# New placement of the ranked node tiles, with the shared SBUF arena laid out again around larger row buffers

A Trainium2 kernel in raw Bass, reviewed for correctness before it was run.

## The reference

~~~python
import numpy as np
import jax
import jax.numpy as jnp
def _softmax(x, axis=-1):
    return jax.nn.softmax(x, axis=axis)
def _gelu(x):
    return jax.nn.gelu(x, approximate=True)
def _silu(x):
    return jax.nn.silu(x)
def _sigmoid(x):
    return jax.nn.sigmoid(x)
def _layernorm(x, axis=-1, eps=1e-05):
    m = jnp.mean(x, axis=axis, keepdims=True)
    v = jnp.var(x, axis=axis, keepdims=True)
    return (x - m) / jnp.sqrt(v + eps)
def _scatter_add(tgt, idx, src, axis=0):
    return tgt.at[idx].add(src)
def _segment_sum(src, seg, n):
    return jax.ops.segment_sum(src, seg, n)
kernel_name = 'mk_adj_preln_d4_adj_r2_58a23c'
def setup_inputs(seed: int=0):
    np.random.seed(seed)
    _w = jnp.asarray
    def _rec_inputs():
        import jax
        import jax.numpy as jnp
        _gk = jax.random.key(seed)
        x = -0.000929 + 1 * jax.random.normal(jax.random.fold_in(_gk, 1), (8, 2048, 64), jnp.float32)
        _a = jax.random.bernoulli(jax.random.fold_in(_gk, 2), 0.000976562, (2048, 2048))
        _a = jnp.logical_or(_a, jnp.swapaxes(_a, -1, -2))
        _a = jnp.logical_or(_a, jnp.eye(2048, dtype=bool))
        adj = _a.astype(jnp.int32)
        return (x, adj)
    x, adj = _rec_inputs()
    def _L0_gnn_setup():
        import jax, jax.numpy as jnp
        import numpy as np
        ALPHA = 0.2
        BN_EPS = 1e-05
        NEG_INF = -9000000000000000.0
        key = jax.random.key(seed)
        k1, k2, k3, k4 = jax.random.split(key, 4)
        B, N, Fin, Fout = (4, 2048, 64, 64)
        h = jax.random.normal(k1, (B, N, Fin), dtype=jnp.float32)
        adj = jax.random.randint(k2, (N, N), 0, 2, dtype=jnp.int32)
        gain = 1.414
        bW = gain * np.sqrt(6.0 / (Fin + Fout))
        W = jax.random.uniform(k3, (Fin, Fout), dtype=jnp.float32, minval=-bW, maxval=bW)
        ba = gain * np.sqrt(6.0 / (2 * Fout + 1))
        a = jax.random.uniform(k4, (2 * Fout, 1), dtype=jnp.float32, minval=-ba, maxval=ba)
        gamma = jnp.ones((N,), dtype=jnp.float32)
        beta = jnp.zeros((N,), dtype=jnp.float32)
        return {'h': h, 'adj': adj, 'W': W, 'a': a, 'gamma': gamma, 'beta': beta}
    _L0_gnn_all = _L0_gnn_setup()
    _L0_gnn_in = {k: v for k, v in _L0_gnn_all.items() if k in ('W', 'a', 'gamma', 'beta')}
    del _L0_gnn_all
    def _L1_gnn_setup():
        import jax, jax.numpy as jnp
        import numpy as np
        NEG = -1e+16
        LN_EPS = 1e-05
        def _gat_layer(h, mask, b):
            scores = jnp.einsum('...nd,...md->...nm', h, h)
            scores = jnp.where(mask, scores, NEG)
            attn = jax.nn.softmax(scores, axis=-1)
            return jnp.einsum('...nm,...md->...nd', attn, h) + b
        key = jax.random.key(seed)
        ks = jax.random.split(key, 6)
        B, N, C, H, D = (8, 1024, 64, 4, 64)
        x = jax.random.normal(ks[0], (B, N, C), dtype=jnp.float32)
        graph = jax.random.randint(ks[1], (N, N), 0, 2, dtype=jnp.int32)
        bnd_h = float(np.sqrt(6.0 / (C + D)))
        Wh = jax.random.uniform(ks[2], (H, D, C), jnp.float32, -bnd_h, bnd_h)
        bh = jnp.zeros((H, D), jnp.float32)
        bnd_o = float(np.sqrt(6.0 / (H * D + D)))
        Wo = jax.random.uniform(ks[3], (D, H * D), jnp.float32, -bnd_o, bnd_o)
        bo = jnp.zeros((D,), jnp.float32)
        gamma = jnp.ones((D,), jnp.float32)
        beta = jnp.zeros((D,), jnp.float32)
        return {'x': x, 'graph': graph, 'Wh': Wh, 'bh': bh, 'Wo': Wo, 'bo': bo, 'gamma': gamma, 'beta': beta}
    _L1_gnn_all = _L1_gnn_setup()
    _L1_gnn_in = {k: v for k, v in _L1_gnn_all.items() if k in ('Wh', 'bh', 'Wo', 'bo', 'gamma', 'beta')}
    del _L1_gnn_all
    def _L2_gnn_setup():
        import jax, jax.numpy as jnp
        import numpy as np
        B, N, C_IN, C_OUT = (8, 2048, 64, 64)
        NEG_INF = -9000000000000000.0
        LEAKY_SLOPE = 0.01
        key = jax.random.key(seed)
        kx, ka, kw, kq, kk = jax.random.split(key, 5)
        X = jax.random.normal(kx, (B, N, C_IN), dtype=jnp.float32)
        A = jax.random.randint(ka, (N, N), 0, 2, dtype=jnp.int32)
        def xavier(k, shape):
            fan_in, fan_out = shape
            bound = 1.414 * np.sqrt(6.0 / (fan_in + fan_out))
            return jax.random.uniform(k, shape, jnp.float32, -bound, bound)
        weight = xavier(kw, (C_IN, C_OUT))
        query = xavier(kq, (C_IN, C_OUT))
        key_p = xavier(kk, (C_IN, C_OUT))
        return {'X': X, 'A': A, 'weight': weight, 'query': query, 'key_p': key_p}
    _L2_gnn_all = _L2_gnn_setup()
    _L2_gnn_in = {k: v for k, v in _L2_gnn_all.items() if k in ('weight', 'query', 'key_p')}
    del _L2_gnn_all
    def _L3_gnn_setup():
        import jax, jax.numpy as jnp
        import numpy as np
        ALPHA = 0.2
        MASK_VAL = -9000000000000000.0
        B, N, FIN, FOUT = (8, 1024, 64, 64)
        key = jax.random.key(seed)
        k1, k2, k3, k4 = jax.random.split(key, 4)
        x = jax.random.normal(k1, (B, N, FIN), dtype=jnp.float32)
        adj = jax.random.randint(k2, (N, N), 0, 2, dtype=jnp.int32)
        W = jax.random.normal(k3, (FOUT, FIN), dtype=jnp.float32) * 0.1
        a = jax.random.normal(k4, (2 * FOUT, 1), dtype=jnp.float32) * 0.1
        return {'x': x, 'adj': adj, 'W': W, 'a': a}
    _L3_gnn_all = _L3_gnn_setup()
    _L3_gnn_in = {k: v for k, v in _L3_gnn_all.items() if k in ('W', 'a')}
    del _L3_gnn_all
    return {'x': x, 'adj': adj, 'L0_gnn_W': _L0_gnn_in['W'], 'L0_gnn_a': _L0_gnn_in['a'], 'L0_gnn_gamma': _L0_gnn_in['gamma'], 'L0_gnn_beta': _L0_gnn_in['beta'], 'L1_gnn_Wh': _L1_gnn_in['Wh'], 'L1_gnn_bh': _L1_gnn_in['bh'], 'L1_gnn_Wo': _L1_gnn_in['Wo'], 'L1_gnn_bo': _L1_gnn_in['bo'], 'L1_gnn_gamma': _L1_gnn_in['gamma'], 'L1_gnn_beta': _L1_gnn_in['beta'], 'L2_gnn_weight': _L2_gnn_in['weight'], 'L2_gnn_query': _L2_gnn_in['query'], 'L2_gnn_key_p': _L2_gnn_in['key_p'], 'L3_gnn_W': _L3_gnn_in['W'], 'L3_gnn_a': _L3_gnn_in['a']}
def reference(x, adj, L0_gnn_W, L0_gnn_a, L0_gnn_gamma, L0_gnn_beta, L1_gnn_Wh, L1_gnn_bh, L1_gnn_Wo, L1_gnn_bo, L1_gnn_gamma, L1_gnn_beta, L2_gnn_weight, L2_gnn_query, L2_gnn_key_p, L3_gnn_W, L3_gnn_a):
    import jax
    import jax.numpy as jnp
    def _L0_gnn_ref(h, adj, W, a, gamma, beta):
        import jax, jax.numpy as jnp
        import numpy as np
        ALPHA = 0.2
        BN_EPS = 1e-05
        NEG_INF = -9000000000000000.0
        N = adj.shape[0]
        Fout = W.shape[1]
        dk = jnp.asarray(N, h.dtype) ** 0.5
        Wh = jnp.einsum('bnf,fo->bno', h, W)
        Wh1 = Wh @ a[:Fout]
        Wh2 = Wh @ a[Fout:]
        e = (Wh1 + jnp.swapaxes(Wh2, 1, 2)) / dk
        e = jax.nn.leaky_relu(e, negative_slope=ALPHA)
        scores = jnp.where(adj[None] > 0, e, NEG_INF)
        attention = jax.nn.softmax(scores, axis=2)
        h_prime = jnp.einsum('bij,bjo->bio', attention, Wh)
        mean = h_prime.mean(axis=(0, 2), keepdims=True)
        var = h_prime.var(axis=(0, 2), keepdims=True)
        h_prime = gamma[None, :, None] * (h_prime - mean) * jax.lax.rsqrt(var + BN_EPS) + beta[None, :, None]
        out = h_prime + h
        return jax.nn.elu(out)
    def _L1_gnn_ref(x, graph, Wh, bh, Wo, bo, gamma, beta):
        import jax, jax.numpy as jnp
        import numpy as np
        NEG = -1e+16
        LN_EPS = 1e-05
        def _gat_layer(h, mask, b):
            scores = jnp.einsum('...nd,...md->...nm', h, h)
            scores = jnp.where(mask, scores, NEG)
            attn = jax.nn.softmax(scores, axis=-1)
            return jnp.einsum('...nm,...md->...nd', attn, h) + b
        B, N, C = x.shape
        H, D, _ = Wh.shape
        mask = graph + jnp.eye(N, dtype=graph.dtype) > 0
        h = jnp.einsum('bnc,hdc->bhnd', x, Wh)
        out_h = _gat_layer(h, mask[None, None], bh[None, :, None, :])
        cat = jnp.transpose(out_h, (0, 2, 1, 3)).reshape(B, N, H * D)
        z = jax.nn.leaky_relu(cat, negative_slope=0.2)
        h2 = jnp.einsum('bnk,dk->bnd', z, Wo)
        out2 = _gat_layer(h2, mask[None], bo)
        z2 = jax.nn.leaky_relu(out2, negative_slope=0.2)
        mu = jnp.mean(z2, axis=-1, keepdims=True)
        var = jnp.mean(jnp.square(z2 - mu), axis=-1, keepdims=True)
        out = (z2 - mu) * jax.lax.rsqrt(var + LN_EPS) * gamma + beta
        return out
    def _L2_gnn_ref(X, A, weight, query, key_p):
        import jax, jax.numpy as jnp
        import numpy as np
        B, N, C_IN, C_OUT = (8, 2048, 64, 64)
        NEG_INF = -9000000000000000.0
        LEAKY_SLOPE = 0.01
        n = X.shape[1]
        idx = jnp.arange(n)
        adj = A.at[idx, idx].set(1)
        out = jnp.einsum('bni,io->bno', X, weight)
        q = jnp.einsum('bni,io->bno', X, query)
        k = jnp.einsum('bni,io->bno', X, key_p)
        att = jnp.einsum('bnd,bmd->bnm', q, k)
        att = jax.nn.leaky_relu(att, LEAKY_SLOPE)
        att = jnp.where(adj[None, :, :] > 0, att, NEG_INF)
        att = jax.nn.softmax(att, axis=-1)
        return jnp.einsum('bnm,bmo->bno', att, out)
    def _L3_gnn_ref(x, adj, W, a):
        import jax, jax.numpy as jnp
        import numpy as np
        ALPHA = 0.2
        MASK_VAL = -9000000000000000.0
        B, N, FIN, FOUT = (8, 1024, 64, 64)
        h = jnp.einsum('bnf,of->bno', x, W)
        f_out = h.shape[-1]
        a1 = a[:f_out, 0]
        a2 = a[f_out:, 0]
        e_i = h @ a1
        e_j = h @ a2
        e = jax.nn.leaky_relu(e_i[:, :, None] + e_j[:, None, :], negative_slope=ALPHA)
        e = jnp.where(adj[None, :, :] > 0, e, MASK_VAL)
        attention = jax.nn.softmax(e, axis=2)
        h_prime = jnp.einsum('bij,bjo->bio', attention, h)
        return jax.nn.relu(h_prime)
    h = jnp.maximum(_layernorm(x, axis=-1), 0.0)
    x = x + _L0_gnn_ref(h, adj, L0_gnn_W, L0_gnn_a, L0_gnn_gamma, L0_gnn_beta)
    h = jnp.maximum(_layernorm(x, axis=-1), 0.0)
    x = x + _L1_gnn_ref(h, adj, L1_gnn_Wh, L1_gnn_bh, L1_gnn_Wo, L1_gnn_bo, L1_gnn_gamma, L1_gnn_beta)
    h = jnp.maximum(_layernorm(x, axis=-1), 0.0)
    x = x + _L2_gnn_ref(h, adj, L2_gnn_weight, L2_gnn_query, L2_gnn_key_p)
    h = jnp.maximum(_layernorm(x, axis=-1), 0.0)
    x = x + _L3_gnn_ref(h, adj, L3_gnn_W, L3_gnn_a)
    return x
_drawn_inputs = setup_inputs
def setup_inputs(seed=0):
    import zlib
    import numpy as np
    out = dict(_drawn_inputs(seed))
    spreads = {'L0_gnn_gamma': (1.0, 0.2),
     'L0_gnn_beta': (0.0, 0.1),
     'L1_gnn_bh': (0.0, 0.1),
     'L1_gnn_bo': (0.0, 0.1),
     'L1_gnn_gamma': (1.0, 0.2),
     'L1_gnn_beta': (0.0, 0.1)}
    factors = {'L0_gnn_a': 8.0, 'L3_gnn_a': 4.889}
    for name, (base, spread) in spreads.items():
        noise = np.random.default_rng([zlib.crc32(name.encode()), seed]).standard_normal(out[name].shape)
        drawn = base * np.exp(spread * noise) if base else spread * noise
        out[name] = jnp.asarray(drawn.astype(out[name].dtype))
    for name, factor in factors.items():
        out[name] = (out[name] * factor).astype(out[name].dtype)
    return out
~~~

## The kernel before

This version passed the check below.

Parts that the change does not touch are left out, as marked.

~~~python
import concourse.bass as bass
from concourse import mybir
from contextlib import ExitStack
F32 = mybir.dt.float32
F16 = mybir.dt.float16
I32 = mybir.dt.int32
ALU = mybir.AluOpType
ACT = mybir.ActivationFunctionType
AX = mybir.AxisListType
P = 128
B, N, D = 8, 2048, 64
NT = N // P
E = B * D
HEADS = 4
EPS = 1e-5
NEG = -9e15
DK = float(N) ** 0.5
NL = 16
RW = D + 2
NI = 2 + 2 * NL + 1
BY_RANK = [13, 8, 7, 7, 6, 6, 5, 5, 5, 5, 4, 4, 4, 3, 3, 2]
PLACE_OF = [8, 4, 5, 6, 7, 9, 10, 11, 12, 13, 14, 15, 3, 2, 1, 0]
SLOTS = [BY_RANK[PLACE_OF.index(t)] for t in range(NT)]
NU = 5
UNITS = [dict(heads=1, w=RW, slope=0.2, factor=1.0 / DK, add=True),
         dict(heads=HEADS, w=D, slope=None, factor=1.0, add=False),
         dict(heads=1, w=D, slope=None, factor=1.0, add=False),
         dict(heads=1, w=D, slope=0.01, factor=1.0, add=False),
         dict(heads=1, w=RW, slope=0.2, factor=1.0, add=True)]
NRB = 4
ROWBUF = [max(SLOTS[i::NRB]) * RW * B for i in range(NRB)]
AHEAD = 2
CHUNK = 6
NWB = 3
NSC = 3
NHR = 4
NPS = 4
JOB_AT = [0, NT, NT * (HEADS + 1), NT * (HEADS + 2), NT * (HEADS + 3)]
def job(u, t, h=0):
    return JOB_AT[u] + UNITS[u]["heads"] * t + h
def chunks(t):
    K = SLOTS[t]
    n = -(-K // CHUNK)
    return [(K * c // n, K * (c + 1) // n - K * c // n) for c in range(n)]
def act_part(u, n):
    return max(1, n // 4) if UNITS[u]["add"] else n // 3 if u in (1, 2) else n // 2
CHUNK_OF = {}
ACT_SIGNALS = {}
CHUNKS_BY, ACT_BY = [], []
def count_chunks():
    act = 0
    for u, un in enumerate(UNITS):
        for t in range(NT):
            if un["add"]:
                act += 1
            else:
                for h in range(un["heads"]):
                    for c, (_, n) in enumerate(chunks(t)):
                        CHUNK_OF[u, t, h, c] = len(CHUNK_OF)
                        act += act_part(u, n) > 0
                        ACT_SIGNALS[u, t, h, c] = act
            CHUNKS_BY.append(len(CHUNK_OF))
            ACT_BY.append(act)
count_chunks()
def last_chunk(u, t, h=0):
    return CHUNK_OF[u, t, h, len(chunks(t)) - 1]
TURN_OF = {(0, t): t for t in range(NT)}
for m in range(-1, NT + 10):
    for what, t in (("own", m + 1), ("next", m - 6)):
        if 0 <= t < NT:
            TURN_OF[what, t] = len(TURN_OF)
def gathered_by(g):
    return 16 * sum(SLOTS[i % NT] - 1 for i in range(g % NRB, g + 1, NRB))
def heads_job(j):
    return divmod(j, HEADS) if 0 <= j < NT * HEADS else None
H2 = -1
FAR_UNITS = ([dict(layer=0, keys=0, values=0, own=0, w=RW, slope=0.2, factor=1.0 / DK, add=True)]
             + [dict(layer=1, keys=h, values=h, own=h, w=D, slope=None, factor=1.0, add=False)
                for h in range(HEADS)]
             + [dict(layer=1, keys=H2, values=H2, own=None, w=D, slope=None, factor=1.0, add=False)]
             + [dict(layer=2, keys=0, values=1, own=2, w=D, slope=0.01, factor=1.0, add=False)]
             + [dict(layer=3, keys=0, values=0, own=0, w=RW, slope=0.2, factor=1.0, add=True)])
PROJ = [(1, RW), (HEADS, D), (3, D), (1, RW)]
BRANCHES = [[0], [1, 2, 3, 4, 5], [6], [7]]
NST, NOT = 4, 3
LAG = {0: 3, HEADS + 1: 4, HEADS + 2: 1}
PREP = 5
def stored_by(layer, slot):
    return 16 * len(range(slot, 4 * NT * (layer + 1), NST))
def far_steps(u):
    return NT + (LAG[u] + PREP - 1 if u in LAG else 5)
NV = 32
INFO_PARTS = [(0, 8), (8, 14), (14, NT)]
ROWS_ENDED = {5: [0], 6: [1], 7: [2], 8: [3], 9: [4, 5], 10: [6], 11: [7], 12: [8], 13: [9, 10], 14: [11],
              15: [12, 13, 14, 15]}
def program(nc, x, adj, L0_W, L0_a, L0_gamma, L0_beta, L1_Wh, L1_bh, L1_Wo, L1_bo, L1_gamma, L1_beta,
            L2_weight, L2_query, L2_key, L3_W, L3_a, out):
    xs = nc.dram_tensor("xs", (N, E), F32, kind="Internal").ap()
    info = nc.dram_tensor("info", (N, NI), F32, kind="Internal").ap()
    tabs = [nc.dram_tensor(f"tab{l}", (PROJ[l][0] * N, B * PROJ[l][1]), F32, kind="Internal").ap() for l in range(4)]
    h1_rows = nc.dram_tensor("h1_rows", (N, E), F32, kind="Internal").ap()
    h2_table = nc.dram_tensor("h2_table", (N, E), F32, kind="Internal").ap()
    h3_rows = nc.dram_tensor("h3_rows", (N, E), F32, kind="Internal").ap()
    finished = nc.dram_tensor("finished", (N, E), F32, kind="Internal").ap()
    tables = [tabs[0], h1_rows, h2_table, h3_rows, tabs[3]]
    ctx = ExitStack()
    with ctx:
        def sb(name, shape, dt=F32):
            return ctx.enter_context(nc.sbuf_tensor(name, shape, dt))
        def sem(name):
            return ctx.enter_context(nc.semaphore(name))
        big_w = 48512
        big = sb("big", [P, big_w])
        def taker(start):
            at = [start]
            def take(width):
                at[0] += width
                assert at[0] <= big_w, at[0]
                return big[:, at[0] - width:at[0]]
            return take
        X = big[:, 0:NT * E].rearrange("p (t e) -> p t e", t=NT)
        take = taker(NT * E)
        rowbuf = [take(w) for w in ROWBUF]
        wide_at = NT * E + sum(ROWBUF)
        wide = take(NWB * CHUNK * E)
        wbuf = wide.rearrange("p (i k e) -> p i k e", i=NWB, k=CHUNK)
        H0 = wide[:, 0:NT * E].rearrange("p (t e) -> p t e", t=NT)
        prod = take(CHUNK * E)
        work_at = wide_at + (NWB + 1) * CHUNK * E
        work = take(10 * E).rearrange("p (s e) -> p s e", s=10)
        sqn = take(2 * E).rearrange("p (s e) -> p s e", s=2)
        hring = take(NHR * E).rearrange("p (s e) -> p s e", s=NHR)
        nstage = take(NPS * 4 * RW).rearrange("p (s e) -> p s e", s=NPS)
        sc = take(NSC * BY_RANK[0] * B * HEADS).rearrange("p (s e) -> p s e", s=NSC)
        sc2 = take(BY_RANK[0] * B)
        hTo, aT, zA, zB = (work[:, 2 * i:2 * i + 2, :] for i in range(4))
        hT3 = zA
        no, na = work[:, 0:4, :], work[:, 4:6, :]
        take = taker(NT * E)
        mask = take(NT * N // 2).bitcast(F16).rearrange("p (t n) -> p t n", t=NT)
        wload = take(16 * D)
        XR = H0
        take = taker(wide_at + NT * E)
        ranked = take(N // 2).bitcast(F16)
        take = taker(wide_at + NT * E)
        later = take(4 * E // 2).bitcast(F16).rearrange("p (q s) -> p q s", q=4)
        triangle = take(2 * E).rearrange("p (i s) -> p i s", i=2)
        before, ones16 = (take(P // 2).bitcast(F16) for _ in range(2))
        onehot = take(E // 2).bitcast(F16)
        counts = take(E // 2).bitcast(F16)
        spread = take(N // 2).bitcast(F16).rearrange("p (t j) -> p t j", t=NT)
        classes, classi = take(NV), take(NV).bitcast(I32)
        take = taker(work_at)
        adjt = take(3 * N).bitcast(I32).rearrange("p (s n) -> p s n", s=3)
        places = take(N // 2).bitcast(F16)
        lists = take(NT * NL).rearrange("p (t k) -> p t k", t=NT)
        XI = take(NT * NI).rearrange("p (t e) -> p t e", t=NT)
        ones = take(P)
        cand = take(64).rearrange("p (i c) -> p i c", i=2)
        take = taker(work_at + 10 * E + 6 * E + NPS * 4 * RW)
        turned_w = take(3 * P).rearrange("p (i c) -> p i c", i=3)
        wqk = take(2 * P).rearrange("p (i c) -> p i c", i=2)
        abc = take(4 * D).rearrange("p (l o) -> p l o", l=2)
        valid = take(NT * NL).rearrange("p (t k) -> p t k", t=NT)
        junk = take(P)
        wtmp = take(D)
        xT, sqT, rT = work[:, 0:2, :], work[:, 2:4, :], work[:, 4:8, :]
        take = taker(NT * E)
        far_H = take(NT * E).rearrange("p (t e) -> p t e", t=NT)
        far_out = take(NT * E).rearrange("p (t e) -> p t e", t=NT)
        far_rows = [take(NT * RW) for _ in range(3)]
        far_kT, far_qT, far_e, far_pT, far_bias = (take(N) for _ in range(5))
        far_adj = take(N).bitcast(I32)
        stage = take(NST * E).rearrange("p (s e) -> p s e", s=NST)
        ot = take(NOT * E).rearrange("p (s e) -> p s e", s=NOT)
        aux = take(2 * E).rearrange("p (s e) -> p s e", s=2)
        hT = take(2 * E).rearrange("p (s e) -> p s e", s=2)
        sq = take(E)
        far_q, other = take(P), take(P)
        far_pairs = [take(2 * NT).rearrange("p (t c) -> p t c", c=2) for i in range(2)]
        ident = sb("ident", [P, P])
        WB = [sb("WB0", [P, 1, 2, RW]), sb("WB1", [P, HEADS, 2, D]), sb("WB2", [P, 3, 2, D]),
              sb("WB3", [P, 1, 2, RW])]
        WoB = sb("WoB", [P, HEADS, 2, D])
        MB = sb("MB", [P, HEADS + 1, 2, D])
        bh = sb("bh", [P, 2 * HEADS])
        rows64 = sb("rows64", [P, 3, D])
        centring = sb("centring", [P, P])
        averaging = sb("averaging", [P, P])
        SI = sb("SI", [P, NT, NI])
        mx = sb("mx", [P, 2, B * HEADS])
        stats = sb("stats", [P, 4, NT * B])
        sd = sb("sd", [P, NT * B])
        bn = sb("bn", [P, 2, 16])
        ln = sb("ln", [P, 4, 2 * B])
        epsc = sb("epsc", [P, 1])
        far_sum = sb("far_sum", [P, 3])
        small = sb("small", [P, 16, NT])
        flag = sb("flag", [P, 1], I32)
        placei = sb("placei", [P, NT], I32)
        iot = sb("iot", [P, NT], I32)
        gbias = SI[:, :, 2 + NL:2 + 2 * NL]
        gidx = SI[:, :, 2:2 + NL].bitcast(I32)
        gamma = SI[:, :, 0:1]
        beta = SI[:, :, 1:2]
        node = SI[:, :, 2 + 2 * NL:].bitcast(I32)
        PS = ctx.enter_context(nc.psum_tensor("PS", [P, 8 * 512], F32))
        def bank(i, n=1):
            return PS[:, i * 512:(i + n) * 512]
        tps = [bank(0), bank(1)]
        pps = [bank(2), bank(3), bank(4), bank(5)]
        wps = [bank(6), bank(7)]
        proj = pps[0:2] + wps
        C_BANK = [0, 1, 6]
        adj_loaded = [sem(f"adj_loaded{i}") for i in range(3)]
        adj_used = sem("adj_used")
        x_in = sem("x_in")
        w_in = sem("w_in")
        iota_made = sem("iota_made")
        ident_made = sem("ident_made")
        consts_made = sem("consts_made")
        triangle_made = sem("triangle_made")
        triangle_cast = sem("triangle_cast")
        onehot_made = sem("onehot_made")
        tiles_counted = sem("tiles_counted")
        counts_made = sem("counts_made")
        rank_summed = sem("rank_summed")
        place_made = sem("place_made")
        spread_made = sem("spread_made")
        places_summed = sem("places_summed")
        places_made = sem("places_made")
        places_cast = sem("places_cast")
        lists_made = sem("lists_made")
        info_scattered = sem("info_scattered")
        xc_made = sem("xc_made")
        xc_squared = sem("xc_squared")
        xvar_made = sem("xvar_made")
        xvar_logged = sem("xvar_logged")
        xvar_rooted = sem("xvar_rooted")
        h0_made = sem("h0_made")
        h0_turned = sem("h0_turned")
        bad_made = sem("bad_made")
        bad_summed = sem("bad_summed")
        flag_made = sem("flag_made")
        ordered = sem("ordered")
        w_turned = sem("w_turned")
        wqk_made = sem("wqk_made")
        w_multiplied = sem("w_multiplied")
        w_copied = sem("w_copied")
        w_terms = sem("w_terms")
        w_built = sem("w_built")
        order_done = sem("order_done")
        after_order = sem("after_order")
        scattered = sem("scattered")
        info_loaded = sem("info_loaded")
        x_part_loaded = [sem(f"x_part_loaded{i}") for i in range(4)]
        var_logged = sem("var_logged")
        bn_logged = sem("bn_logged")
        bn_affine = sem("bn_affine")
        z_logged = sem("z_logged")
        turned = sem("turned")
        turn_freed = sem("turn_freed")
        hrow_stored = [sem(f"hrow_stored{i}") for i in range(NHR)]
        half_stored = [sem(f"half_stored{i}") for i in range(NPS)]
        half_projected = sem("half_projected")
        half_staged = sem("half_staged")
        gathered = [sem(f"gathered{i}") for i in range(NRB)]
        self_loaded = [sem(f"self_loaded{i}") for i in range(NRB)]
        own_turned = sem("own_turned")
        ownT_made = sem("ownT_made")
        q_made = sem("q_made")
        q_used = sem("q_used")
        scored = sem("scored")
        exped = sem("exped")
        normed = sem("normed")
        dve_weighed = sem("dve_weighed")
        pool_weighed = sem("pool_weighed")
        act_weighed = sem("act_weighed")
        chunk_summed = sem("chunk_summed")
        summed = sem("summed")
        aggT_made = sem("aggT_made")
        z_made = sem("z_made")
        z_out = sem("z_out")
        z_added = sem("z_added")
        wo_summed = sem("wo_summed")
        h2_out = sem("h2_out")
        x_added = sem("x_added")
        beta_added = sem("beta_added")
        sum_used = sem("sum_used")
        o_scaled = sem("o_scaled")
        o_affine = sem("o_affine")
        o_relu = sem("o_relu")
        x1_added = sem("x1_added")
        mean_made = sem("mean_made")
        centred = sem("centred")
        squared = sem("squared")
        var_made = sem("var_made")
        sd_made = sem("sd_made")
        h_made = sem("h_made")
        h_turned = sem("h_turned")
        hT_made = sem("hT_made")
        attended = sem("attended")
        bn_made = sem("bn_made")
        bn_rooted = sem("bn_rooted")
        elu_in = sem("elu_in")
        elu_exped = sem("elu_exped")
        z_mean = sem("z_mean")
        z_centred = sem("z_centred")
        z_squared = sem("z_squared")
        z_var = sem("z_var")
        z_rooted = sem("z_rooted")
        x_final = sem("x_final")
        put_in_order = sem("put_in_order")
        out_stored = sem("out_stored")
        x_loaded = sem("x_loaded")
        z_leaky = sem("z_leaky")
        projected = sem("projected")
        staged = sem("staged")
        stage_stored = [sem(f"stage_stored{i}") for i in range(NST)]
        h2_stored = sem("h2_stored")
        z_turned = sem("z_turned")
        zT_made = sem("zT_made")
        wo_made = sem("wo_made")
        wo_out = sem("wo_out")
        h2_summed = sem("h2_summed")
        z_inverse = sem("z_inverse")
        z_affine = sem("z_affine")
        x1_made = sem("x1_made")
        f_sum_used = sem("f_sum_used")
        far_loaded = sem("far_loaded")
        far_adj_loaded = sem("far_adj_loaded")
        far_source = sem("far_source")
        far_turned = sem("far_turned")
        far_kT_made = sem("far_kT_made")
        far_q_made = sem("far_q_made")
        far_bias_made = sem("far_bias_made")
        far_scored = sem("far_scored")
        far_masked = sem("far_masked")
        far_p_turned = sem("far_p_turned")
        far_pT_made = sem("far_pT_made")
        far_summed = sem("far_summed")
        dve_done_far = [scored, normed, dve_weighed, q_used, sum_used, x_added, x1_added, o_scaled]
        block = ctx.enter_context(nc.Block())
        ADJ = adj.rearrange("(t p) n -> p t n", p=P)
        def bd(ap):
            return ap.rearrange("p (b d) -> p b d", d=D)
        def over_d(ap, n):
            return ap.unsqueeze(2).to_broadcast([P, n, D])
        def feature(r):
            return rows64[:, r, :].unsqueeze(1).to_broadcast([P, B, D])
        def width(u):
            return UNITS[u]["w"] * B
        def rows_of(u, t):
            return rowbuf[t % NRB][:, 0:SLOTS[t] * width(u)].rearrange("p (k e) -> p k e", e=width(u))
        def scores(u, t):
            nh, K = UNITS[u]["heads"], SLOTS[t]
            return sc[:, t % NSC, 0:nh * K * B].rearrange("p (h k b) -> p h k b", h=nh, k=K)
        def q_half(hp, h):
            lo = 4 + 2 * hp
            return bank(lo, 2).rearrange("p (q g c) -> p q g c", q=4, g=2)[:, :, h % 2, :]
# ... lines 361 to 370 left out
        def rows_written(engine, u):
            if u in (0, 4):
                for i in range(NPS):
                    engine.wait_ge(half_stored[i], 16 * (2 * NT // NPS) * (1 if u == 0 else 2))
            else:
                for i in range(NHR):
# ... lines 377 to 404 left out
        def _(sp):
# ... lines 406 to 412 left out
            def store_halves(l, t):
                if 0 <= t < NT:
                    for q in range(2):
                        m = 2 * (NT * (l // 3) + t) + q
                        sp.wait_ge(half_staged, m + 1)
                        sp.dma_start(tabs[l][t * P:(t + 1) * P, q * 4 * RW:(q + 1) * 4 * RW], nstage[:, m % NPS, :])\
                          .then_inc(half_stored[m % NPS], 16)
            sp.wait_ge(scattered, 16 * NT)
            for i in range(4):
# ... lines 422 to 467 left out
            def far_away():
# ... lines 469 to 477 left out
                sp.wait_ge(ordered, 1)
                for i in range(NPS):
                    sp.wait_ge(half_stored[i], 16 * (2 * NT // NPS))
                for t in range(NT):
                    sp.dma_start(X[:, t, :].rearrange("p (b d) -> p b d", b=B),
# ... lines 483 to 684 left out
        def _(act):
# ... lines 686 to 742 left out
            def halves(l, t, parts):
                if 0 <= t < NT:
                    for q in parts:
                        m = 2 * (NT * (l // 3) + t) + q
                        act.wait_ge(half_projected, m + 1)
                        if m >= NPS:
                            act.wait_ge(half_stored[m % NPS], 16 * (m // NPS))
                        b = bank(4 + q) if l == 0 else bank(7 - 6 * q)
                        act.activation(nstage[:, m % NPS, :], b[:, 0:4 * RW], ACT.Copy).then_inc(half_staged, 1)
            for s in range(NT + 6):
                halves(0, s - 5, (0, 1))
# ... lines 754 to 771 left out
            def near():
# ... lines 773 to 793 left out
                def exp(u, t):
                    if 0 <= t < NT:
                        act.wait_ge(scored, NT * u + t + 1)
                        S = sc[:, t % NSC, 0:UNITS[u]["heads"] * SLOTS[t] * B]
# ... lines 798 to 1012 left out
        def _(pe):
# ... lines 1014 to 1064 left out
            def half(l, t, q, hT_):
# ... lines 1066 to 1069 left out
                for i in range(2):
                    mm = pe.matmul(b[:, i * 2 * RW:(i + 1) * 2 * RW], hT_[:, (2 * q + i) * P:(2 * q + i + 1) * P],
                                   blocks(WB[l][:, 0, :, :]), start=True, stop=True)
                mm.then_inc(half_projected, 1)
# ... lines 1074 to 1101 left out
            def near():
                def add_up(u, t, h=0):
# ... lines 1104 to 1109 left out
                    if UNITS[u]["add"]:
# ... lines 1111 to 1113 left out
                        K = SLOTS[t]
# ... lines 1115 to 1333 left out
        def _(dve):
# ... lines 1335 to 1378 left out
            run(dve.tensor_copy(XI[:, :, NI - 1].bitcast(I32), iot[:, :]))
            run(dve.memset(XI[:, :, 2 + NL:3 + NL], 0.0))
            run(dve.memset(cap, float(BY_RANK[-1])))
            dve.wait_ge(rank_summed, 1)
            earlier = triangle[:, 0, :]
            run(dve.tensor_tensor(earlier, bank(1), onehot, ALU.mult))
            run(dve.tensor_reduce(rank, earlier.rearrange("p (v t) -> p t v", v=NV), AX.X, ALU.add))
            run(dve.tensor_scalar(place, rank, float(P * PLACE_OF[0]), None, ALU.add))
            for r in range(1, NT):
                further = PLACE_OF[r] - PLACE_OF[r - 1] - 1
                if further:
                    run(dve.tensor_scalar(tmp, rank, float(P * r), float(P * further), ALU.is_ge, ALU.mult))
# ... lines 1391 to 1407 left out
            for c in range(NT):
                run(dve.tensor_tensor(ranked, mask[:, c, :], places, ALU.mult))
                for q in range(4):
                    run(dve.max(cand[:, 0, q * 8:(q + 1) * 8], ranked[:, q * (N // 4):(q + 1) * (N // 4)]))
                run(dve.max(lists[:, c, 0:8], cand[:, 0, :]))
                run(dve.match_replace(cand[:, 1, :], lists[:, c, 0:8], cand[:, 0, :], 0.0))
                run(dve.max(lists[:, c, 8:16], cand[:, 1, :]))
                for part, (lo, hi) in enumerate(INFO_PARTS):
                    if c == hi - 1:
                        run(dve.tensor_scalar(valid[:, lo:hi, :], lists[:, lo:hi, :], 0.0, None, ALU.is_gt))
                        run(dve.tensor_scalar(lists[:, lo:hi, :], lists[:, lo:hi, :], -1.0, 0.0, ALU.add, ALU.max))
                        run(dve.tensor_copy(XI[:, lo:hi, 2:2 + NL].bitcast(I32), lists[:, lo:hi, :]))
                        tell(dve.tensor_scalar(XI[:, lo:hi, 3 + NL:2 + 2 * NL], valid[:, lo:hi, 0:NL - 1], -NEG, NEG,
                                               ALU.mult, ALU.add), lists_made, part + 1)
                for t in ROWS_ENDED.get(c, []):
# ... lines 1423 to 1433 left out
            def near():
# ... lines 1435 to 1484 left out
                def add_terms(u, t):
                    if 0 <= t < NT:
                        K = SLOTS[t]
# ... lines 1488 to 1800 left out
W_LOADS = 16 * (2 * (4 + 2 + 3) + 2 + 2 + 3)
_INS = ['x', 'adj', 'L0_gnn_W', 'L0_gnn_a', 'L0_gnn_gamma', 'L0_gnn_beta', 'L1_gnn_Wh', 'L1_gnn_bh', 'L1_gnn_Wo',
        'L1_gnn_bo', 'L1_gnn_gamma', 'L1_gnn_beta', 'L2_gnn_weight', 'L2_gnn_query', 'L2_gnn_key_p', 'L3_gnn_W',
        'L3_gnn_a']
def kernel(**inputs):
# ... lines 1806 to 1811 left out
    for name in _INS:
        a = _np.ascontiguousarray(inputs[name])
        arrays[f"in_{name}"] = a
        args.append(nc.dram_tensor(f"in_{name}", a.shape, _mybir.dt.from_np(a.dtype), kind="ExternalInput").ap())
    args.append(nc.dram_tensor("out_0", (B, N, D), _mybir.dt.float32, kind="ExternalOutput").ap())
# ... lines 1817 to 1820 left out
~~~

## The change

The change spreads the tiles by degree, so that the heavy ones stand in the middle and the lighter ones fall away on both sides. The gather load of neighbouring tiles then becomes more even. This makes the fourth row buffer larger, and the space comes from two `work` slots that no view uses. `lists` moves into the free end of the `wide`/`prod` area, and the arena grows by 32 words per partition.

~~~diff
--- before.py
+++ after.py
@@ -18,9 +18,9 @@
 NL = 16
 RW = D + 2
 NI = 2 + 2 * NL + 1
 BY_RANK = [13, 8, 7, 7, 6, 6, 5, 5, 5, 5, 4, 4, 4, 3, 3, 2]
-PLACE_OF = [8, 4, 5, 6, 7, 9, 10, 11, 12, 13, 14, 15, 3, 2, 1, 0]
+PLACE_OF = [8, 7, 6, 9, 5, 10, 3, 4, 11, 12, 2, 13, 14, 1, 15, 0]
 SLOTS = [BY_RANK[PLACE_OF.index(t)] for t in range(NT)]
 NU = 5
 UNITS = [dict(heads=1, w=RW, slope=0.2, factor=1.0 / DK, add=True),
          dict(heads=HEADS, w=D, slope=None, factor=1.0, add=False),
@@ -108,9 +108,9 @@
         def sb(name, shape, dt=F32):
             return ctx.enter_context(nc.sbuf_tensor(name, shape, dt))
         def sem(name):
             return ctx.enter_context(nc.semaphore(name))
-        big_w = 48512
+        big_w = 48544
         big = sb("big", [P, big_w])
         def taker(start):
             at = [start]
             def take(width):
@@ -126,9 +126,9 @@
         wbuf = wide.rearrange("p (i k e) -> p i k e", i=NWB, k=CHUNK)
         H0 = wide[:, 0:NT * E].rearrange("p (t e) -> p t e", t=NT)
         prod = take(CHUNK * E)
         work_at = wide_at + (NWB + 1) * CHUNK * E
-        work = take(10 * E).rearrange("p (s e) -> p s e", s=10)
+        work = take(8 * E).rearrange("p (s e) -> p s e", s=8)
         sqn = take(2 * E).rearrange("p (s e) -> p s e", s=2)
         hring = take(NHR * E).rearrange("p (s e) -> p s e", s=NHR)
         nstage = take(NPS * 4 * RW).rearrange("p (s e) -> p s e", s=NPS)
         sc = take(NSC * BY_RANK[0] * B * HEADS).rearrange("p (s e) -> p s e", s=NSC)
@@ -149,16 +149,16 @@
         onehot = take(E // 2).bitcast(F16)
         counts = take(E // 2).bitcast(F16)
         spread = take(N // 2).bitcast(F16).rearrange("p (t j) -> p t j", t=NT)
         classes, classi = take(NV), take(NV).bitcast(I32)
+        lists = take(NT * NL).rearrange("p (t k) -> p t k", t=NT)
         take = taker(work_at)
         adjt = take(3 * N).bitcast(I32).rearrange("p (s n) -> p s n", s=3)
         places = take(N // 2).bitcast(F16)
-        lists = take(NT * NL).rearrange("p (t k) -> p t k", t=NT)
         XI = take(NT * NI).rearrange("p (t e) -> p t e", t=NT)
         ones = take(P)
         cand = take(64).rearrange("p (i c) -> p i c", i=2)
-        take = taker(work_at + 10 * E + 6 * E + NPS * 4 * RW)
+        take = taker(work_at + 8 * E + 6 * E + NPS * 4 * RW)
         turned_w = take(3 * P).rearrange("p (i c) -> p i c", i=3)
         wqk = take(2 * P).rearrange("p (i c) -> p i c", i=2)
         abc = take(4 * D).rearrange("p (l o) -> p l o", l=2)
         valid = take(NT * NL).rearrange("p (t k) -> p t k", t=NT)
~~~

## The check

The check is the build for the chip, then a run in the instruction-level simulator with its race detector on. The run must end, and the outputs must be finite and agree with the reference within bounds. The ways it can end:

A. it passes
B. a data race: two accesses to the same memory (SBUF, PSUM or DRAM) that nothing orders, a PSUM bank conflict among them
C. a semaphore race: a wait that different increments can meet, or an increment or clear that is not ordered with a wait and can change what the wait sees
D. deadlock or hang: instructions wait on each other for ever, whether the build finds the cycle, the simulator stops, or the run times out
E. NaN or inf turns up in an output or on the way
F. wrong values: finite, but they differ from the reference by more than the check allows
G. a read of memory that was never written or still holds another tile's data, or an access out of bounds
H. the build refuses the kernel: no space, an operand or instruction that the hardware rules do not allow, or a check of the builder such as low-precision accumulation
I. the chip stops the program with an error

## The review, before the run

**Placement.** The new `PLACE_OF` is a permutation of 0..15. `SLOTS` becomes [2,3,4,5,5,6,7,8,13,7,6,5,5,4,4,3]. Negative `further` terms work: rank 128 gives 128 + 1024 - 256 = 896 = 7·128. Zero terms are skipped, as before. `chunks`, `CHUNK_OF`, `ACT_SIGNALS` and `gathered_by` all derive from `SLOTS`, so waits and increments move together. No deadlock or semaphore fault appears in the visible code.

**Space.** `ROWBUF` is now (13,7,7,8)·528 = 18480 words, where it was 17424.
- `wide_at` = 26672 and `work_at` = 38960.
- From there: `work` ends at 43056, `sqn` at 44080, `hring` at 46128, `nstage` at 47184, `sc` at 48432, `sc2` at 48536. This fits 48544.
- With the other tensors the total is about 212.4 KB per partition. The Trainium skill's SBUF page gives about 208 KiB usable on trn2, so it fits narrowly.

**Views of `work`.** `hTo, aT, zA, zB` and `xT, sqT, rT` end at slot 8. `no, na` end at slot 6. Dropping slots 8 and 9 is safe for them.

**`lists`.** The temporaries from `wide_at + NT*E` up to `classi` take 3776 words, and `lists` brings this to 4032. The room up to `work_at` is 4096. `ranked` covers only the first 1024 of these words. Safe.

**`turned_w` to `wtmp`.** They start at `work_at + 8*E + 6*E + NPS*4*RW`, the start of `sc`, and take 1344 of 1352 words. Safe.

**The order-phase taker at `work_at`.** This deserves the least trust. Offsets from `work_at`:
- Before: `nstage` began at 16E = 8192. `adjt`, `places`, `lists`, `XI`, `ones` and `cand` ended at 8176, so nothing touched `nstage`.
- After: `nstage` begins at 14E = 7168. `adjt` (6144) and `places` (1024) already reach 7168. `XI` is 7168..7728, `ones` 7728..7856, `cand` 7856..7920.
- The `nstage` slots of 264 words are 7168..7432, 7432..7696, 7696..7960 and 7960..8224.

So `XI` lies over slots 0, 1 and the start of 2, and `ones` and `cand` lie in slot 2. Moving `lists` saved 256 words where 1008 were needed.

**Lifetimes.** `nstage` is live in the same phase. ScalarE runs `for s in range(NT + 6): halves(0, s - 5, (0, 1))` ahead of `near()`. Its store is `act.activation(nstage[:, m % NPS, :], b[:, 0:4 * RW], ACT.Copy)`. For m = 0..3 the only wait is `act.wait_ge(half_projected, m + 1)`; the `half_stored` wait starts at m = 4. Neither says anything about `lists_made` or `info_scattered`.

VectorE meanwhile runs the c loop. It writes and reads `cand` on every c, and writes `XI` at c = 7, 13 and 15. Rows are handled inside this loop by `ROWS_ENDED`, row 0 at c = 5 and row 1 at c = 6. Their halves can therefore be projected and staged while later lists are still being built. Row 1's first half (m = 2) writes slot 2 over `cand`. Row 0's halves write slots 0 and 1 over `XI`, which VectorE still fills and the info scatter still has to read. SP also reads these slots in `store_halves`.

The engines synchronise only through semaphores, as the Trainium skill's architecture overview states. No visible wait orders these accesses. The row code under `ROWS_ENDED` is left out; a wait there or in TensorE that holds all projection until the scatter has finished would close this, and the interleaving argues against one.

**Values.** Without a detector, the staged halves would also destroy the node numbers and zero biases set in `XI` before the loop, giving wrong indices. The race detector should stop the run first.

**Other aliases.** `hring` now lies over `adjt`'s end and `places`. It already lay over order-phase temporaries, and its use belongs to the later phase. No PSUM bank assignment changes.

Chances: A 6%, B 84%, C 1%, D 2%, E 1%, F 4%, G 1%, H 1%, I 0%.

Forecast: B

## The result

The version failed with a data race.

~~~text
RaceCondition: Single-core race (core 0)
WRITE(big) without proper synchronization with prior op WRITE(big) which is DVE instruction #195, but this WRITE is only synchronized with DVE instructions through #193.
Prior Instruction I-18069 : DVE Max wait:S[order_done]>=152 out=[dt.float32@big_set+46816:[[48544, 128], [1, 8]]] in=[dt.float16@big_set+69728:[[97088, 128], [1, 512]]]  update:S[order_done]++1
Current Instruction I-4727 : ACT Activation wait:S[half_projected]>=3 out=[dt.float32@big_set+46656:[[48544, 128], [1, 264]]] in=[dt.float32@PS_set+2048:[[4096, 128], [1, 264]], 0, 1, 0] func=ActivationFunctionType.Copy  update:S[half_staged]++1
~~~

## The repair

A later version passed the same check. Against the failing version:

~~~diff
--- before.py
+++ after.py
@@ -124,50 +124,49 @@
         wide_at = NT * E + sum(ROWBUF)
         wide = take(NWB * CHUNK * E)
         wbuf = wide.rearrange("p (i k e) -> p i k e", i=NWB, k=CHUNK)
         H0 = wide[:, 0:NT * E].rearrange("p (t e) -> p t e", t=NT)
         prod = take(CHUNK * E)
         work_at = wide_at + (NWB + 1) * CHUNK * E
         work = take(8 * E).rearrange("p (s e) -> p s e", s=8)
         sqn = take(2 * E).rearrange("p (s e) -> p s e", s=2)
         hring = take(NHR * E).rearrange("p (s e) -> p s e", s=NHR)
-        nstage = take(NPS * 4 * RW).rearrange("p (s e) -> p s e", s=NPS)
         sc = take(NSC * BY_RANK[0] * B * HEADS).rearrange("p (s e) -> p s e", s=NSC)
         sc2 = take(BY_RANK[0] * B)
+        nstage = take(NPS * 4 * RW).rearrange("p (s e) -> p s e", s=NPS)
         hTo, aT, zA, zB = (work[:, 2 * i:2 * i + 2, :] for i in range(4))
         hT3 = zA
         no, na = work[:, 0:4, :], work[:, 4:6, :]
         take = taker(NT * E)
         mask = take(NT * N // 2).bitcast(F16).rearrange("p (t n) -> p t n", t=NT)
         wload = take(16 * D)
         XR = H0
         take = taker(wide_at + NT * E)
         ranked = take(N // 2).bitcast(F16)
         take = taker(wide_at + NT * E)
         later = take(4 * E // 2).bitcast(F16).rearrange("p (q s) -> p q s", q=4)
         triangle = take(2 * E).rearrange("p (i s) -> p i s", i=2)
         before, ones16 = (take(P // 2).bitcast(F16) for _ in range(2))
         onehot = take(E // 2).bitcast(F16)
         counts = take(E // 2).bitcast(F16)
         spread = take(N // 2).bitcast(F16).rearrange("p (t j) -> p t j", t=NT)
         classes, classi = take(NV), take(NV).bitcast(I32)
-        lists = take(NT * NL).rearrange("p (t k) -> p t k", t=NT)
         take = taker(work_at)
         adjt = take(3 * N).bitcast(I32).rearrange("p (s n) -> p s n", s=3)
         places = take(N // 2).bitcast(F16)
+        lists = take(NT * NL).rearrange("p (t k) -> p t k", t=NT)
         XI = take(NT * NI).rearrange("p (t e) -> p t e", t=NT)
         ones = take(P)
         cand = take(64).rearrange("p (i c) -> p i c", i=2)
-        take = taker(work_at + 8 * E + 6 * E + NPS * 4 * RW)
+        valid = take(NT * NL).rearrange("p (t k) -> p t k", t=NT)
         turned_w = take(3 * P).rearrange("p (i c) -> p i c", i=3)
         wqk = take(2 * P).rearrange("p (i c) -> p i c", i=2)
         abc = take(4 * D).rearrange("p (l o) -> p l o", l=2)
-        valid = take(NT * NL).rearrange("p (t k) -> p t k", t=NT)
         junk = take(P)
         wtmp = take(D)
         xT, sqT, rT = work[:, 0:2, :], work[:, 2:4, :], work[:, 4:8, :]
         take = taker(NT * E)
         far_H = take(NT * E).rearrange("p (t e) -> p t e", t=NT)
         far_out = take(NT * E).rearrange("p (t e) -> p t e", t=NT)
         far_rows = [take(NT * RW) for _ in range(3)]
         far_kT, far_qT, far_e, far_pT, far_bias = (take(N) for _ in range(5))
         far_adj = take(N).bitcast(I32)
~~~

## Which parts matter

Each of these was run through the same check:

- only the part of the repair at lines 133 to 136 (from `nstage = take(NPS * 4 * RW).rearrange("p (s e) -> p s e", s=NPS)`) of the failing version: failed with a data race ("RaceCondition: Single-core race (core 0) / WRITE(big) without proper synchronization with prior op READ(big) that updates half_stored2 to 16, but this WRITE only waited on half_stored2 >= 0. The prior op is SDMA packets on HWDGE queue of SP (qSPDynamicHW) engines 0,1,2,3,4,5,6,7,8,9,10,11,12,13,14,15 (#38 on engine 0). / Prior Instruction I-107 :  SP DMACopy wait:S[half_staged]>=3 out=[dt.float32@tab0_set+67584:[[528, 128], [1, 264]]] in=[dt.float32@big_set+48008:[[48544, 128], [1, 264]]] queue=qSPDynamicHW mode=Copy oob_is_err=True cce_op=AluOpType.bypa")
- only the part of the repair at lines 157 to 157 (from `XI = take(NT * NI).rearrange("p (t e) -> p t e", t=NT)`) of the failing version: failed with a data race ("RaceCondition: Single-core race (core 0) / WRITE(big) without proper synchronization with prior op READ(big) which is DVE instruction #191, but this WRITE is only synchronized with DVE instructions through #184. / Prior Instruction I-18060 : DVE MatchReplace wait:S[order_done]>=149 out=[dt.float32@big_set+47104:[[48544, 128], [1, 32]]] in=[dt.float32@big_set+46224:[[48544, 128], [1, 8]], dt.float32@big_set+47072:[[48544, 128], [1, 32]]] imm_value=0.0  update:S[order_done]++1")
- only the part of the repair at lines 160 to 160 (from `take = taker(work_at + 8 * E + 6 * E + NPS * 4 * RW)`) of the failing version: failed with a data race, as before
- the repair without its part at lines 133 to 136 (from `nstage = take(NPS * 4 * RW).rearrange("p (s e) -> p s e", s=NPS)`) of the failing version: failed with a data race ("RaceCondition: Single-core race (core 0) / WRITE(big) without proper synchronization with prior op READ(big) which is DVE instruction #191, but this WRITE is only synchronized with DVE instructions through #184. / Prior Instruction I-18060 : DVE MatchReplace wait:S[order_done]>=149 out=[dt.float32@big_set+47104:[[48544, 128], [1, 32]]] in=[dt.float32@big_set+46224:[[48544, 128], [1, 8]], dt.float32@big_set+47072:[[48544, 128], [1, 32]]] imm_value=0.0  update:S[order_done]++1")
- the repair without its part at lines 153 to 153 (from `lists = take(NT * NL).rearrange("p (t k) -> p t k", t=NT)`) of the failing version: passed the check
- the repair without its part at lines 164 to 164 (from `valid = take(NT * NL).rearrange("p (t k) -> p t k", t=NT)`) of the failing version: was refused by the build ("AssertionError: 48672 /   line 1817, in kernel: program(nc, *args) /   line 165, in program: junk = take(P)")

## Why

**The overlap.** `work = take(8 * E)` gives up two slots, so everything taken after it moves down by 2·512 words relative to `work_at`. The order-phase `take = taker(work_at)` still starts at `work_at`. In offsets from `work_at`:
- Before the change, `nstage` began at 8192 and the order-phase views ended at 8176.
- After it, `nstage` begins at 7168. `adjt` and `places` reach 7168, `XI` runs to 7728, `ones` to 7856 and `cand` to 7920. Moving `lists` away saved only 256 words.

With `work_at` = 38960, `cand` starts at 46816 and `nstage` slot 2 at 46656 (264 words). These are the two addresses in the message.

**The order of events.** `half_projected>=3` belongs to m = 2, the first half of row 1. `if m >= NPS:` skips the `half_stored` wait, so `half_projected` is the only semaphore that this instruction itself waits on. That wait reaches back through TensorE, and by the message the write is ordered behind VectorE only through #193.

The prior write, #195, reads the start of `ranked`, so it is the q = 0 `dve.max`. A variant's MatchReplace is #191 and reads `lists` at 46224 = 46128 + 6·16, so it belongs to c = 6. If the numbering is the same in both runs:
- #192 is that trip's last max.
- #193 is the work for row 1, which `ROWS_ENDED` puts at c = 6.
- #195 is the first max of c = 7.

Row 1 is released and projected while VectorE goes on using `cand`.

**The repair.** Two parts work together.
- Lines 133 to 136 put `nstage` behind `sc` and `sc2`, at 8520 to 9576. The order-phase views through `cand` then end at 8176.
- Line 160 takes `valid` right after `cand`, at 8176 to 8432, also below `nstage`.

The first part alone failed. There `valid` stayed at 48080 to 48336 and `nstage` slot 2 moved to 48008 to 48272, the source of the SP store in that message. The racing write is not printed; the write of `valid` in the c loop fits.

Without the first part, `lists` is back at 46128 inside slot 0, and MatchReplace #191 races. The sync through #184 fits row 0's release and the m = 0 write, which is also not printed. Line 160 alone failed with a data race, as before.

This is a cure, because buffers live at the same time no longer share words. In the repair `nstage` overlaps `turned_w` to `wtmp` instead. The detector accepted that, so it found those uses ordered, though the ordering lines are not visible.

**The other parts.** Deleting the earlier `lists` (line 153) has no effect: the repair passed without it. Line 164 is needed with line 160: it removes the second `valid`, which would take the name again; keeping both ran out of space at 48672. Line 157 moves `lists` back. By the arithmetic either place is free, but the repair without it was not run. `PLACE_OF` is unchanged by the repair; it led to the larger row buffers, for which the two `work` slots were given up.

**Not settled.** Whether `PLACE_OF` computes right values in the failing version is not shown by that run. The pass of the repair, which keeps it, shows that it does there.

## On a chip

It could do harm on a chip as well: the Trainium skill's architecture overview says the engines are synchronised only through semaphores, so ScalarE could replace candidates in `cand` between the VectorE max that writes them and the one that reads them. By the code, the staged halves of row 0 also land on `XI`, whose node numbers and zero biases are set before the loop, so wrong indices could be scattered. No run on a chip is shown.

## The review in hindsight

The review was right, in letter and in place. The deciding step was to lay both takers out as offsets from `work_at`, before and after. That showed `nstage` falling from 8192 to 7168 while the order-phase views still reached 7920.

It then asked whether the two are live at once and used `ROWS_ENDED` to argue that rows are released inside the c loop. "Row 1's first half (m = 2) writes slot 2 over `cand`" is exactly the pair in the message. It also checked the only wait on the writer, `half_projected`, and noted that `half_stored` is skipped for m = 0..3.

It marked a wait in the row code that is left out, or in TensorE, as what could close the suspicion, and weighed it correctly. Its finding that the new home of `lists` is safe agrees with the arithmetic. The run that kept that first `lists` does not test it, since the name was taken again further down.

## What to carry to other kernels

When an arena is carved by several cursors, shrinking one buffer moves everything after it, while another cursor's views stay where they are. Write out the offsets of every cursor before and after, and recheck each new overlap, not only that the total fits. For each overlap, find the wait that separates the last use of one view from the first use of the other. A ring buffer's first trips often skip its reuse wait, and moving one buffer can create a new overlap, as the half repair did with `valid`.
